# A change to a kernel

A Trainium2 kernel in raw Bass. Each change is traced through the code before it is run; then its result is given, and at the end why.

## The inputs

From the reference program:

~~~python
kernel_name = 'mk_decoder_preln_d4_seqx_r8_1f1ff6'
~~~

The reference program's inputs, by name, type and shape:

~~~text
x: float32 [8, 256, 128]
ctx_1024: float32 [8, 512, 128]
mask_BxSxS2_ik1: int32 [8, 256, 512]
mask_SxS2_ik0: int32 [256, 512]
L0_attn_wq: float32 [128, 1024]
L0_attn_wk_down: float32 [128, 64]
L0_attn_wv_down: float32 [128, 64]
L0_attn_wk_up: float32 [32, 128]
L0_attn_wv_up: float32 [32, 128]
L0_attn_wo: float32 [1024, 128]
L0_xattn_w_q: float32 [128, 128]
L0_xattn_w_k: float32 [128, 128]
L0_xattn_w_v: float32 [128, 128]
L0_xattn_w_o: float32 [128, 128]
L0_ffn_gate_w: float32 [16, 128]
L0_ffn_w1: float32 [16, 128, 512]
L0_ffn_w2: float32 [16, 512, 128]
L1_attn_Wq: float32 [8, 128, 16]
L1_attn_bq: float32 [8, 16]
L1_attn_Wk: float32 [8, 128, 16]
L1_attn_bk: float32 [8, 16]
L1_attn_Wv: float32 [8, 128, 16]
L1_attn_bv: float32 [8, 16]
L1_attn_Wc2q: float32 [8, 16, 8]
L1_attn_bc2q: float32 [8, 8]
L1_attn_Wo: float32 [128, 128]
L1_attn_bo: float32 [128]
L1_attn_g1: float32 [128]
L1_attn_beta1: float32 [128]
L1_attn_g2: float32 [128]
L1_attn_beta2: float32 [128]
L1_attn_W1: float32 [128, 512]
L1_attn_b1: float32 [512]
L1_attn_Wm: float32 [512, 8]
L1_attn_bm: float32 [8]
L1_attn_Wqo: float32 [8, 512]
L1_attn_bqo: float32 [512]
L1_attn_W2: float32 [512, 128]
L1_attn_b2: float32 [128]
L1_xattn_Wq: float32 [128, 128]
L1_xattn_bq: float32 [128]
L1_xattn_Wk: float32 [128, 128]
L1_xattn_bk: float32 [128]
L1_xattn_Wv: float32 [128, 128]
L1_xattn_bv: float32 [128]
L1_xattn_Wo: float32 [128, 128]
L1_xattn_bo: float32 [128]
L1_ffn_gate_query: float32 [16, 128]
L1_ffn_log_temp: float32 []
L1_ffn_w1: float32 [16, 128, 512]
L1_ffn_b1: float32 [16, 512]
L1_ffn_w2: float32 [16, 512, 128]
L1_ffn_b2: float32 [16, 128]
L2_attn_Wq: float32 [128, 1024]
L2_attn_Wkv: float32 [128, 512]
L2_attn_Wo: float32 [1024, 128]
L2_attn_bo: float32 [128]
L2_xattn_Wq: float32 [128, 128]
L2_xattn_bq: float32 [128]
L2_xattn_Wk: float32 [128, 128]
L2_xattn_bk: float32 [128]
L2_xattn_Wv: float32 [128, 128]
L2_xattn_bv: float32 [128]
L2_ffn_gate_w: float32 [8, 128]
L2_ffn_expert_gate: float32 [8, 352, 128]
L2_ffn_expert_up: float32 [8, 352, 128]
L2_ffn_expert_down: float32 [8, 128, 352]
L2_ffn_shared_gate: float32 [352, 128]
L2_ffn_shared_up: float32 [352, 128]
L2_ffn_shared_down: float32 [128, 352]
L3_attn_Wa: float32 [3072, 128]
L3_attn_Wout_w: float32 [128, 1024]
L3_attn_Wout_b: float32 [128]
L3_xattn_Wq: float32 [128, 128]
L3_xattn_bq: float32 [128]
L3_xattn_Wk: float32 [128, 128]
L3_xattn_bk: float32 [128]
L3_xattn_Wv: float32 [128, 128]
L3_xattn_bv: float32 [128]
L3_xattn_Wo: float32 [128, 128]
L3_xattn_bo: float32 [128]
L3_ffn_router_w: float32 [32, 128]
L3_ffn_router_b: float32 [32]
L3_ffn_weights1: float32 [32, 128, 32]
L3_ffn_bias1: float32 [32, 32]
L3_ffn_weights2: float32 [32, 32, 128]
L3_ffn_bias2: float32 [32, 128]
~~~

## The kernel

This version passes the check below. Parts that the changes do not touch are left out, as marked.

~~~python
import concourse.bass as bass
from concourse import mybir
from concourse.alu_op_type import AluOpType as ALU
from contextlib import ExitStack
import numpy as np
F32 = mybir.dt.float32
BF16 = mybir.dt.bfloat16
I32 = mybir.dt.int32
U32 = mybir.dt.uint32
ACT = mybir.ActivationFunctionType
AX = mybir.AxisListType.X
P = 128
B = 8
S = 256
QT = S // P
NT = B * QT
KX = 512
EPS = 1e-5
QUARTER = 4
MAX_ROW = 72
STACK = MAX_ROW + 3
M_LATER = 2
M1_AT = 1
RING = 8
BANK = 512
MASKED_FINITE = -1e9
MASKED = -1e30
class Step:
    def __init__(self, sem, per_pass):
        self.sem, self.per_pass = sem, per_pass
    def after(self, b, k):
        return b * self.per_pass + (k + 1)
def wait_step(eng, step, b, k):
    eng.wait_ge(step.sem, step.after(b, k))
class Semaphores:
    def __init__(self, nc, ctx, prefix):
        self.nc, self.ctx, self.prefix, self.used, self.steps = nc, ctx, prefix, [], []
    def __call__(self, name):
        self.used.append(self.ctx.enter_context(self.nc.semaphore(self.prefix + name)))
        return self.used[-1]
    def step(self, name, per_pass):
        self.steps.append(Step(self(name), per_pass))
        return self.steps[-1]
    def start(self, eng):
        for step in self.steps:
            eng.sem_inc(step.sem, 1)
# ... lines 47 to 56 left out
            def _(sp):
                for first, end in runs:
                    sp.sem_clear(range(first, end))
def attention(nc, x_sb, const, w, cfg):
# ... lines 61 to 70 left out
    nkt = nkeys // P
    vcols = cfg["vcols"]
    small = hd < 32
    gh = 4 if small else hpc
    groups = H // gh
# ... lines 76 to 83 left out
    last_unit = lambda g: ((g + 1) * gh - 1) // hpu
    with ExitStack() as ctx:
        sb = lambda n, s, d=F32: ctx.enter_context(nc.sbuf_tensor(cfg["name"] + n, s, d))
        ps = lambda n, s, d=F32: ctx.enter_context(nc.psum_tensor(cfg["name"] + n, s, d))
        sem = Semaphores(nc, ctx, cfg["name"])
# ... lines 89 to 123 left out
        def source(par):
            return sources[:, par if small else 0, :] if cross else xT[:]
        if small:
# ... lines 127 to 129 left out
            q_dram = nc.dram_tensor(cfg["name"] + "q_dram", [5, P, S], BF16)
            k_dram = nc.dram_tensor(cfg["name"] + "k_dram", [3, P, nkeys], BF16)
            m_dram = nc.dram_tensor(cfg["name"] + "m_dram", [2, 3, H, S], BF16)
            one_rows = nc.dram_tensor(cfg["name"] + "one_rows", [H * nkeys], BF16)
# ... lines 134 to 148 left out
            headsT = sb("headsT", [P, S])
# ... lines 150 to 191 left out
        took = {(who, st): sem.step(f"{who}_took_{st}_", max(1, sum(i[2] == who and stage[n] == st for n, i in enumerate(items))))
                for who in ("act", "dve") for st in range(5)}
        def item(kind, which=0):
            return [n for n, i in enumerate(items) if i[0] == kind][which]
        def made(eng, b, n):
            wait_step(eng, full[stage[n]], b, sum(stage[m] == stage[n] for m in range(n + 1)))
        def taken(eng, b, n):
            key = (items[n][2], stage[n])
            wait_step(eng, took[key], b, sum((items[m][2], stage[m]) == key for m in range(n + 1)))
        def took_sem(n):
            return took[items[n][2], stage[n]].sem
# ... lines 203 to 220 left out
        exp_done = sem.step("exp_done", units)
        pv_done = sem.step("pv_done", groups)
# ... lines 223 to 227 left out
        o_done = sem.step("o_done", groups)
# ... lines 229 to 241 left out
        mask_made = sem("mask_made")
        def outputs(g, par):
            if small:
                return ps_o[:, 0, 1:2] if g == groups else ps_o[:, 0, g % 2:g % 2 + 1]
            return ps_o[:, (par * (groups + 1) + g) % 2]
        def two_back(eng, step, b):
            if not (isinstance(b, int) and b == 0):
                wait_step(eng, step, b - 1, 0)
        def order_by_parts():
            front = [("ln", 0), ("ln_rest", 0)]
            for n, it in enumerate(items):
                if it[0] == "m":
                    front.append(("negate", it[1]))
                front.append(("item", n))
            m_first = front.index(("item", item("m")))
            if halves == 2:
                front.remove(("item", item("m", 1)))
                front.insert(m_first + M_LATER, front.pop(m_first))
            rear, g, unread = [], 0, []
            for u in range(units + 4):
                if u < units:
                    rear.append(("scores", u))
                if u == 1:
                    rear.append(("project", 0))
                if u == 2:
                    rear.append(("add", 0))
                rear += [("outputs", k) for k in unread]
                unread = []
                while g < groups and last_unit(g) + 2 <= u:
                    rear.append(("values", g))
                    unread.append(g)
                    g += 1
            both = []
            for i, (kind, k) in enumerate(rear):
                both.append((kind, k, -1 if kind in ("project", "add") else 0))
                if halves == 2 and i == M1_AT:
                    both.append(("item", item("m", 1), 0))
                places = max(1, len(rear) * 9 // 10)
                both += [(f[0], f[1], 1) for j, f in enumerate(front) if min(j * places // len(front), len(rear) - 1) == i]
            return both
        def order_by_slots():
            after_scores = {0: [("negate", 1, 0), ("ln", 0, 2)], 2: [("outputs", 3, -1)], 6: [("outputs", 0, 0)],
                            8: [("negate", 0, 1)], 10: [("outputs", 1, 0)], 14: [("outputs", 2, 0)]}
            between = {1: [("item", item("m", 1), 0)], 2: [("item", item("q8"), 2)], 3: [("item", item("k"), 2)],
                       4: [("item", item("norm", 0), -1)], 5: [("item", item("norm", 1), -1)],
                       6: [("item", item("headsT"), -1)], 7: [("project", 0, -1)], 9: [("item", item("m", 0), 1)]}
            at_end = {0: [("ln_rest", 0, 2), ("stack", 3, 1)], 1: [("item", item("x"), 2), ("values", 3, -1)],
                      2: [("item", item("v"), 1)], 3: [("split", 0, 2)], 5: [("values", 0, 0)], 7: [("add", 0, -1)],
                      9: [("values", 1, 0)], 10: [("stack", 0, 2)], 11: [("stack", 1, 2)], 12: [("stack", 2, 2)],
                      13: [("values", 2, 0)]}
            first = {a: n for n, (kind, a, who) in enumerate(items) if kind == "s"}
            slots = []
            for u in range(units):
                slots.append(("scores", u, 0))
                slots += after_scores.get(u, [])
                slots.append(("item", first[u, 0], 1))
                slots += between.get(u, [])
                slots.append(("item", first[u, 1], 1))
                slots += at_end.get(u, [])
            return slots
        both = order_by_slots() if small else order_by_parts()
        furthest = 2 if small else 1
        rounds = (B - 1 - furthest) // 2
        order = [(k, off) for kind, k, off in both if kind == "item"]
        bank_of, before = {}, {}
        for pos, (n, off) in enumerate(order):
# ... lines 308 to 314 left out
        def previous(n, b):
            last_n, back = before[n]
            steps = 0
            while isinstance(b, int) and not 0 <= b - back < B:
                last_n, back = before[last_n][0], back + before[last_n][1]
                steps += 1
                if steps > 2 * len(items):
                    return None, 0
            return last_n, back
        def passes(eng, emit):
            def straight(seq):
                for kind, k, off in both:
                    if 0 <= seq + off < B:
                        emit(kind, k, seq + off, (seq + off) % 2)
            if masked and small:
                for seq in range(-furthest, B + 1):
                    straight(seq)
# ... lines 332 to 338 left out
            for seq in range(2 * rounds + 1, B + 1):
                straight(seq)
        def split(eng, name, steps, b):
            x, r, part = whole[name], rest[name], parts[name]
            zero = const["zero"][:].broadcast_to(list(x.shape))
            eng.tensor_tensor(part[:, 0, :], x[:], zero, ALU.add).then_inc(steps.sem, 1)
            wait_step(eng, steps, b, 1)
            eng.tensor_tensor(r[:], x[:], part[:, 0, :], ALU.subtract).then_inc(steps.sem, 1)
            wait_step(eng, steps, b, 2)
            eng.tensor_tensor(part[:, 1, :], r[:], zero, ALU.add).then_inc(steps.sem, 1)
            wait_step(eng, steps, b, 3)
            eng.tensor_tensor(part[:, 2, :], r[:], part[:, 1, :], ALU.subtract).then_inc(steps.sem, 1)
        with nc.Block() as block:
# ... lines 352 to 446 left out
            def _(dve):
# ... lines 448 to 457 left out
                def step(kind, k, b, par):
# ... lines 459 to 567 left out
                    if kind == "outputs" and not small:
                        g, o = k, outputs(k, par)
                        wait_step(dve, pv_done, b, g + 1)
                        dve.reciprocal(sums[:, g % 2, :], o[:, 1, :]).then_inc(sum_steps.sem, 1)
                        wait_step(dve, sum_steps, b, g + 1)
                        if g == 0:
                            wait_step(dve, y_full, b, 0)
                        dve.tensor_tensor(oT[:, g, :], o[:, 0, :], sums[:, g % 2, :], ALU.mult).then_inc(o_done.sem, 1)
                    if kind == "add":
                        wait_step(dve, y_full, b, 1)
# ... lines 578 to 588 left out
            def _(act):
                act.wait_ge(ready, n_ready)
                act.wait_ge(weights, nloads)
                def step(kind, k, b, par):
                    if kind == "item" and items[k][2] == "act":
# ... lines 594 to 597 left out
                        if kind == "x":
                            act.activation(xT[:], bank[:, 0:S], ACT.Copy).then_inc(took_sem(n), 1)
                        elif kind == "some":
                            act.activation(some_row[:], bank[:, 0:S], ACT.Copy).then_inc(took_sem(n), 1)
                        elif kind == "headsT":
                            wait_step(act, y_full, b, 0)
                            act.activation(headsT[:], bank[:, 0:S], ACT.Copy).then_inc(took_sem(n), 1)
                        elif kind == "lat":
                            act.activation(lat[:], bank[0:64, :].rearrange("p (a s) -> p a s", a=2),
                                           ACT.Copy).then_inc(took_sem(n), 1)
                        elif kind == "q8":
                            wait_step(act, q_split, b, 0)
                            if qk_bias:
                                act.activation(whole["q"][:], bank[:, 0:S], ACT.Identity, bias=b_q[:]).then_inc(
                                    took_sem(n), 1)
                            else:
                                act.activation(whole["q"][:], bank[:, 0:S], ACT.Copy).then_inc(took_sem(n), 1)
                        elif kind == "q":
                            if a == 0:
                                two_back(act, t_full, b)
# ... lines 618 to 623 left out
                            last.then_inc(took_sem(n), 1)
                        elif kind == "k":
                            if small:
                                wait_step(act, k_split, b, 0)
                            elif a == 0 and mask_each:
                                two_back(act, t_full, b)
                            k_out = whole["k"][:] if small else kT[:, par, a, :]
# ... lines 631 to 633 left out
                            else:
                                act.activation(k_out, bank[:, 0:nkeys], ACT.Copy).then_inc(took_sem(n), 1)
                        elif kind == "v":
                            if a == 0:
                                two_back(act, pv_done, b)
                            if small:
                                act.activation(v[:, par, :, :, 0:hd], bank.rearrange("p (t h d) -> p t h d", t=nkt, h=H),
                                               ACT.Copy).then_inc(took_sem(n), 1)
                            else:
                                act.activation(v[:, par].rearrange("p t c -> p (t c)")[:, a * BANK:(a + 1) * BANK], bank,
                                               ACT.Copy).then_inc(took_sem(n), 1)
                    if kind == "scores":
                        u = k
                        wait_step(act, t_full, b, u + 1)
                        if u >= 8:
                            wait_step(act, pv_done, b, ((u - 7) * hpu - 1) // gh + 1)
                        elif u == 0:
                            wait_step(act, pv_done, b, 0)
                        pt = ps_t[:, u % 2, :].rearrange("p (h c) -> p h c", h=hpu)[:, :, 0:used]
                        pr = p_ring[:, u % RING, :].rearrange("p (h c) -> p h c", h=hpu)[:, :, 0:used]
                        act.activation(pr, pt, ACT.Exp, scale=scale).then_inc(exp_done.sem, 1)
                    if kind == "outputs" and small:
                        wait_step(act, pv_done, b, k + 1)
                        if k == 0:
                            wait_step(act, full[3], b, 0)
                        act.activation(oT[:, k, :], outputs(k, par)[:, 0, :], ACT.Copy).then_inc(o_done.sem, 1)
                passes(act, step)
            @block.tensor
            def _(pe):
                pe.wait_ge(ready, n_ready)
                pe.wait_ge(weights, nloads)
                if masked and not mask_each:
                    pe.wait_ge(mask_made, 2)
                def step(kind, k, b, par):
                    if kind == "item":
                        n, it = k, items[k]
                        kind, a = it[0], it[1]
                        last_n, back = previous(n, b)
                        if last_n is not None:
                            taken(pe, b - back, last_n)
                        bank = ps_ring[:, bank_of[n], :]
                        if kind == "x":
                            wait_step(pe, ln_done, b, 3 * QT + 1)
                            for t in range(QT):
                                last = pe.transpose(bank[:, t * P:(t + 1) * P], xn[:, t, :], const["ident"][:])
                        elif kind == "some":
                            wait_step(pe, mask_steps, b, mask_steps.per_pass)
                            for t in range(QT):
                                last = pe.matmul(bank[:, t * P:(t + 1) * P], const["ones_bf"][:], some_diag[:, t, :],
                                                 start=True, stop=True)
                        elif kind == "norm":
                            wait_step(pe, o_done, b, groups)
                            for g in range(groups):
                                last = pe.transpose(bank[:, g * P:(g + 1) * P], oT[:, g, a * P:(a + 1) * P], const["ident"][:])
                        elif kind == "headsT":
                            taken(pe, b, item("norm", 1))
                            for t in range(QT):
                                last = pe.transpose(bank[:, t * P:(t + 1) * P], heads_out[:, t].rearrange("p h d -> p (h d)"),
                                                    const["ident"][:])
                        elif kind == "lat":
                            taken(pe, b, item("x"))
                            pe.matmul(bank[0:64, 0:S], w_k[:], xT[:], start=True, stop=True)
                            last = pe.matmul(bank[0:64, S:2 * S], w_v[:], xT[:], start=True, stop=True)
                        elif kind in ("q", "q8"):
                            taken(pe, b, item("x"))
                            a = a or 0
                            last = pe.matmul(bank[:, 0:S], w_q[:, a * P:(a + 1) * P], xT[:], start=True, stop=True)
                            if rope:
                                last = pe.matmul(bank[:, S:2 * S], w_qr[:, a * P:(a + 1) * P], xT[:], start=True, stop=True)
                        elif kind == "k":
                            if cross:
                                wait_step(pe, src_loaded, b, 16)
# ... lines 706 to 730 left out
                        else:
                            h, qt = a
                            if n == first_s:
# ... lines 734 to 736 left out
                                if rope:
                                    wait_step(pe, k_turned, b, 2 * nkc)
                                    wait_step(pe, qm_done, b, H)
                            if small and h % QUARTER == 0 and qt == 0:
                                wait_step(pe, stacked[h // QUARTER], b, 6 * 16)
                            queries = q_stack[0:MAX_ROW, par, h, :] if small else qm[:, par, h, :]
                            keys = k_stack[0:MAX_ROW, par, h, :] if small else kT[:, par, cfg["kchunk"](h), :]
                            for t in ([qt] if qt is not None else range(QT)):
                                seen_keys = P * (t + 1) if causal else nkeys
                                out = bank[:, 0:seen_keys] if qt is not None else bank[:, S * t:S * t + seen_keys]
                                last = pe.matmul(out, queries[:, t * P:(t + 1) * P], keys[:, 0:seen_keys], start=True,
                                                 stop=small or not masked)
                                if masked and not small:
                                    last = pe.matmul(out, const["ident_bf"][:], mask_q[:, t, :], start=False, stop=True)
                                if causal:
# ... lines 752 to 754 left out
                    if kind == "scores":
                        u = k
                        if u % (units // halves) == 0:
                            half = u // (units // halves)
                            if small and isinstance(b, int) and b == 0 and u == 0:
                                pe.wait_ge(ones_in, 6 * 16)
                            if small:
                                wait_step(pe, m_stacked[half], b, 16)
                            else:
                                taken(pe, b, item("m", half))
                        if u >= 2:
                            wait_step(pe, exp_done, b, u - 1)
                        else:
                            wait_step(pe, exp_done, b, 0)
                        for j in range(hpu):
                            h = u * hpu + j
                            for col, t, q0, nq in pieces:
                                out = ps_t[:, u % 2, j * hcols + col:j * hcols + col + nq]
                                queries = q_stack[0:STACK, par, h, :] if small else qm[:, par, h, :]
                                keys = k_stack[0:STACK, par, h, :] if small else kT[:, par, cfg["kchunk"](h), :]
                                last = pe.matmul(out, keys[:, t * P:(t + 1) * P], queries[:, q0:q0 + nq], start=True,
                                          stop=small and not masked)
                                diag = causal
                                if not small:
                                    last = pe.matmul(out, const["max_rows"][:, h, :], m_rows[:, half_of(h), par, q0:q0 + nq],
                                                     start=False, stop=not masked)
                                if masked:
                                    last = pe.matmul(out, const["ident_bf"][:], mask_k[:, par if mask_each else 0, t, q0:q0 + nq], start=False, stop=True)
                                if diag:
                                    last = pe.matmul(out[:, 0:P], const["ident_bf"][:], const["causal_k"][:], start=False,
                                                     stop=True, skip_group_check=True)
                        last.then_inc(t_full.sem, 1)
                    if kind == "values":
                        g = k
                        wait_step(pe, exp_done, b, last_unit(g) + 1)
                        if small:
                            if g == 1:
                                wait_step(pe, x_done, b, 0)
                            elif g >= 2:
                                wait_step(pe, o_done, b, g - 1)
                        elif g == 1:
                            wait_step(pe, x_done, b, 0)
                        else:
                            wait_step(pe, o_done, b, max(0, g - 1))
                        for i, (col, t, q0, nq) in enumerate(pieces):
                            for j in range(gh):
                                h = g * gh + j
                                u = h // hpu
                                c0 = (h % hpu) * hcols + col
                                prob = p_ring[:, u % RING, c0:c0 + nq]
                                if small:
                                    val, rows = v[:, par, t, h, :], slice(32 * j, 32 * j + 32)
                                else:
                                    hv = cfg["vhead"](h)
                                    val, rows = v[:, par, t, hv * hd:(hv + 1) * hd], slice(hd * j, hd * j + hd)
                                last = pe.matmul(outputs(g, par)[rows, 0, q0:q0 + nq], val, prob, start=(i == 0),
                                                 stop=(i == len(pieces) - 1), skip_group_check=True)
                        if not small:
                            for i, (col, t, q0, nq) in enumerate(pieces):
                                for j in range(gh):
                                    h = g * gh + j
                                    u = h // hpu
                                    c0 = (h % hpu) * hcols + col
                                    prob = p_ring[:, u % RING, c0:c0 + nq]
                                    last = pe.matmul(outputs(g, par)[hd * j:hd * j + hd, 1, q0:q0 + nq], const["ones"][:, 0:hd], prob,
                                                     start=(i == 0), stop=(i == len(pieces) - 1), skip_group_check=True)
                        last.then_inc(pv_done.sem, 1)
                    if kind == "project":
                        if small:
                            taken(pe, b, item("headsT"))
                            wait_step(pe, o_done, b, groups)
                        else:
                            wait_step(pe, o_done, b, groups)
                        if groups == 1:
                            wait_step(pe, x_done, b, 0)
                        for t in range(QT):
                            if small:
                                last = pe.matmul(outputs(groups, par)[:, 0, t * P:(t + 1) * P], headsT[:, t * P:(t + 1) * P],
                                                 w_o[:, 0, :], start=True, stop=True)
                                continue
                            for g in range(groups):
                                last = pe.matmul(outputs(groups, par)[:, 0, t * P:(t + 1) * P], oT[:, g, t * P:(t + 1) * P],
                                                 w_o[:, g, :], start=(g == 0), stop=(g == groups - 1))
                        last.then_inc(y_full.sem, 1)
                passes(pe, step)
        sem.clear()
def normalize_all(nc, x_sb, xn, xT, const, name, to_dram=None):
    with ExitStack() as ctx:
        sb = lambda n, s, d=F32: ctx.enter_context(nc.sbuf_tensor(name + n, s, d))
        sem = Semaphores(nc, ctx, name)
# ... lines 845 to 847 left out
        if xT is not None:
            ps_x = ctx.enter_context(nc.psum_tensor(name + "ps_x", [P, 4, BANK], F32))
        stat_steps, powered, normed = sem("stat_steps"), sem("powered"), sem("normed")
        turned, copied, stored = sem("turned"), sem("copied"), sem("stored")
        with nc.Block() as block:
            @block.vector
            def _(dve):
                for t in range(NT):
                    dve.bn_stats(stats[:, t, :], x_sb[:, t, :]).then_inc(stat_steps, 1)
                for t in range(NT):
                    dve.wait_ge(stat_steps, t + 1)
                    dve.bn_aggr(mean_var[:, t, :], stats[:, t, :]).then_inc(stat_steps, 1)
                dve.wait_ge(stat_steps, 2 * NT)
                dve.tensor_scalar(mean_var[:, :, 1], mean_var[:, :, 1], EPS, None, ALU.add).then_inc(stat_steps, 1)
                dve.wait_ge(powered, 1)
                for t in range(NT):
                    dve.tensor_scalar(xn[:, t, :], x_sb[:, t, :], mean_var[:, t, 0:1], rstd[:, t:t + 1], ALU.subtract,
                                      ALU.mult).then_inc(normed, 1)
            @block.gpsimd
            def _(pool):
                pool.wait_ge(stat_steps, 2 * NT + 1)
                pool.tensor_tensor(rstd[:], mean_var[:, :, 1], const["minus_half"][:], ALU.pow).then_inc(powered, 1)
            @block.tensor
            def _(pe):
                for t in range(NT if xT is not None else 0):
                    pe.wait_ge(normed, t + 1)
                    pe.transpose(ps_x[:, t // 4, (t % 4) * P:(t % 4 + 1) * P], xn[:, t, :], const["ident"][:]).then_inc(
                        turned, 1)
            @block.scalar
            def _(act):
                for c in range(4 if xT is not None else 0):
                    act.wait_ge(turned, 4 * (c + 1))
                    act.activation(xT[:, c * BANK:(c + 1) * BANK], ps_x[:, c, :], ACT.Copy).then_inc(copied, 1)
            @block.sync
            def _(sp):
                sem.start(sp)
                if to_dram is not None:
                    for what, dst in to_dram:
                        if what == "xn":
                            sp.wait_ge(normed, NT)
                        s = xn if what == "xn" else x_sb
                        sp.dma_start(dst.rearrange("(t p) d -> p t d", p=P), s[:]).then_inc(stored, 16)
                    sp.wait_ge(stored, 16 * len(to_dram))
        sem.clear()
def ffn_argmax_experts(nc, x_sb, const, w, cfg):
    E, HID = 32, 32
    CH = E * HID // P
    EC = P // HID
    NB = NT * P // BANK
    TB = BANK // P
    with ExitStack() as ctx:
        sb = lambda n, s, d=F32: ctx.enter_context(nc.sbuf_tensor(cfg["name"] + n, s, d))
        sem = Semaphores(nc, ctx, cfg["name"])
# ... lines 901 to 917 left out
        ps = ctx.enter_context(nc.psum_tensor(cfg["name"] + "ps", [P, 8, BANK], F32))
# ... lines 919 to 926 left out
        LOADED = 16 * len(loads)
        with nc.Block() as block:
            @block.sync
            def _(sp):
                sem.start(sp)
                for dst, s in loads:
                    sp.dma_start(dst, s).then_inc(loaded, 16)
            @block.gpsimd
            def _(pool):
                pool.memset(ohTb[:], 0.0)
                pool.memset(ohT[:], 0.0).then_inc(zeroed, 1)
# ... lines 938 to 1019 left out
def ffn_dense_experts(nc, x_sb, const, w, cfg):
    E, HID = 8, 352
    parts = [(0, P), (P, P), (2 * P, HID - 2 * P)]
    NB = NT * P // BANK
    TB = BANK // P
    U = E + 1
    with ExitStack() as ctx:
        sb = lambda n, s, d=F32: ctx.enter_context(nc.sbuf_tensor(cfg["name"] + n, s, d))
        sem = Semaphores(nc, ctx, cfg["name"])
# ... lines 1029 to 1046 left out
        comb_dram = nc.dram_tensor(cfg["name"] + "comb_dram", (NT, E, P), F32, kind="Internal").ap()
        ps = ctx.enter_context(nc.psum_tensor(cfg["name"] + "ps", [P, 8, BANK], F32))
# ... lines 1049 to 1058 left out
        LOADED = 16 * len(loads)
# ... lines 1060 to 1077 left out
                def hidden_products(dve, blk, u):
                    for i, (c0, n) in enumerate(parts):
                        k = 3 * u + i
                        wait_step(dve, g_out, blk, k + 1)
                        wait_step(dve, u_full, blk, k + 1)
                        if i == 0:
                            wait_step(dve, y_full, blk, max(0, u - 1))
                        dve.tensor_tensor(hid[0:n, u % 2, i, :], gated[0:n, k % 2, :], ps[0:n, 2 + k % 2, :], ALU.mult).then_inc(
                            h_out.sem, 1)
                link = [0]
                def chain(ins):
                    link[0] += 1
                    ins.then_inc(route, 1)
                    dve.wait_ge(route, link[0])
                def spread(a):
                    return a.rearrange("p (t a) -> p t a", a=1).broadcast_to([P, NT, E])
# ... lines 1094 to 1161 left out
                def down(blk, u):
                    wait_step(pe, h_out, blk, 3 * u + 3)
                    if u == 0:
                        wait_step(pe, y_out, blk, 0)
                    for i, (c0, n) in enumerate(parts):
                        last = pe.matmul(ps[:, 6, :], w_d[0:n, u, i, :], hid[0:n, u % 2, i, :], start=(u == 0 and i == 0),
                                         stop=(u == U - 1 and i == 2))
                    last.then_inc(y_full.sem, 1)
# ... lines 1170 to 1191 left out
def ffn_capacity_experts(nc, x_sb, const, w, cfg):
    E, HID = 16, 512
    CAP = int(1.25 * NT * P / E)
    HC = HID // P
    PLACES = E * CAP
    HALF = CAP // 2
    PT = PLACES // P
    with ExitStack() as ctx:
        sb = lambda n, s, d=F32: ctx.enter_context(nc.sbuf_tensor(cfg["name"] + n, s, d))
        sem = Semaphores(nc, ctx, cfg["name"])
# ... lines 1202 to 1207 left out
        small = sb("small", [P, 6, NT])
# ... lines 1209 to 1220 left out
        slot_dram = nc.dram_tensor(cfg["name"] + "slot_dram", (PLACES, P), F32, kind="Internal").ap()
        y_dram = nc.dram_tensor(cfg["name"] + "y_dram", (PLACES, P), F32, kind="Internal").ap()
        ps = ctx.enter_context(nc.psum_tensor(cfg["name"] + "ps", [P, 8, BANK], F32))
# ... lines 1224 to 1269 left out
                def chain(ins):
                    link[0] += 1
                    ins.then_inc(route, 1)
                    dve.wait_ge(route, link[0])
                def spread(a):
                    return a.rearrange("p (t a) -> p t a", a=1).broadcast_to([P, NT, E])
                def by_expert(a):
                    return a.rearrange("p (a e) -> p a e", a=1).broadcast_to([P, NT, E])
# ... lines 1278 to 1372 left out
def ffn_choosing_experts(nc, x_sb, const, w, cfg):
    E, HID, CAP, ROUNDS = 16, 512, int(S * 2.0 / 16), 6
    HC = HID // P
    BQ = P // CAP
    J = B // BQ
    ROWS = J * P
    with ExitStack() as ctx:
        sb = lambda n, s, d=F32: ctx.enter_context(nc.sbuf_tensor(cfg["name"] + n, s, d))
        sem = Semaphores(nc, ctx, cfg["name"])
        xn = sb("xn", [P, NT, P])
        xT = sb("xT", [P, NT * P])
        xn_dram = nc.dram_tensor(cfg["name"] + "xn_dram", (NT * P, P), F32, kind="Internal").ap()
        sum_dram = nc.dram_tensor(cfg["name"] + "sum_dram", (NT * P, P), F32, kind="Internal").ap()
# ... lines 1386 to 1409 left out
        ps = ctx.enter_context(nc.psum_tensor(cfg["name"] + "ps", [P, 8, BANK], F32))
# ... lines 1411 to 1456 left out
                def spread(a):
                    return a.rearrange("p (t a) -> p t a", a=1).broadcast_to([P, QT * B, E])
# ... lines 1459 to 1590 left out
def attention_fidelity(nc, x_sb, y_all, const, w, name):
    H, HD, NQ = 8, 16, 8
    ratio, eps_cos = 0.5, 1e-8
    QROWS = H * NQ
    with ExitStack() as ctx:
        sb = lambda n, s, d=F32: ctx.enter_context(nc.sbuf_tensor(name + n, s, d))
        sem = Semaphores(nc, ctx, name)
# ... lines 1598 to 1623 left out
        ps = ctx.enter_context(nc.psum_tensor(name + "ps", [P, 8, BANK], F32))
# ... lines 1625 to 1634 left out
        neg_done, exp_done, p_turned = sem.step("neg_done", 1), sem.step("exp_done", H), sem.step("p_turned", H)
        p_out, o_full = sem.step("p_out", H), sem.step("o_full", 2)
        sum_steps, o_done = sem.step("sum_steps", 4), sem.step("o_done", 2)
# ... lines 1638 to 1641 left out
        LOADED = 16 * len(loads)
        with nc.Block() as block:
            @block.sync
            def _(sp):
                sem.start(sp)
                for dst, s in loads:
                    sp.dma_start(dst, s).then_inc(loaded, 16)
# ... lines 1649 to 1669 left out
            def _(dve):
                dve.wait_ge(ready, 4)
                dve.wait_ge(loaded, LOADED)
                with dve.Fori(0, B) as b:
# ... lines 1674 to 1719 left out
                    def weights(h):
                        s = h % 2
                        wait_step(dve, sin_done, b, h + 1)
                        flat = lambda a: a.rearrange("p t k -> p (t k)")
                        dve.scalar_tensor_tensor(flat(fid[:, s]), flat(sine[:, s]), 0.1, flat(fid[:, s]), ALU.mult,
                                                 ALU.mult).then_inc(u_done.sem, 1)
                        wait_step(dve, u_done, b, h + 1)
                        wait_step(dve, mix_done, b, h + 1)
                        dve.tensor_tensor(z[:, h], fid[:, s], mixed[:, s], ALU.add).then_inc(z_done.sem, 1)
                        wait_step(dve, z_done, b, h + 1)
                        dve.tensor_reduce(mx[:, h, :], z[:, h], AX, ALU.max).then_inc(mx_done.sem, 1)
# ... lines 1731 to 1740 left out
                    for g in range(2):
# ... lines 1742 to 1746 left out
                        wait_step(dve, sum_steps, b, 2 * g + 2)
                        dve.tensor_tensor(oT[:, g, :], ps[:, 7 - g, 0:S], sums[:, g, :], ALU.mult).then_inc(o_done.sem, 1)
                    wait_step(dve, y_full, b, 1)
                    dve.tensor_tensor(attn[:], ps[:, 0, 0:S].rearrange("p (t d) -> p t d", t=QT), xn[:], ALU.add).then_inc(
# ... lines 1751 to 1756 left out
            def _(act):
                act.wait_ge(ready, 4)
                act.wait_ge(loaded, LOADED)
                with act.Fori(0, B) as b:
# ... lines 1761 to 1775 left out
                    for h in range(H):
                        wait_step(act, p_turned, b, max(0, h - 1))
                        for t in range(QT):
                            last = act.activation(prob[:, h % 2, t, :], z[:, h, t, :], ACT.Exp, scale=ratio,
                                                  bias=negm[:, h, t:t + 1])
                        last.then_inc(exp_done.sem, 1)
            @block.tensor
            def _(pe):
                pe.wait_ge(ready, 4)
                pe.wait_ge(loaded, LOADED)
                with pe.Fori(0, B) as b:
# ... lines 1787 to 1810 left out
                    for h in range(H):
# ... lines 1812 to 1822 left out
                        last.then_inc(s_full.sem, 1)
                    def values(g):
                        wait_step(pe, p_out, b, 4 * g + 4)
                        for t in range(QT):
                            for j in range(4):
                                last = pe.matmul(ps[32 * j:32 * j + 32, 7 - g, 0:S], v[:, t, 4 * g + j, :], probT[:, 4 * g + j, t, :],
                                                 start=(t == 0), stop=(t == QT - 1), skip_group_check=True)
                        last.then_inc(o_full.sem, 1)
                    wait_step(pe, mix_done, b, H)
                    for h in range(H):
                        wait_step(pe, exp_done, b, h + 1)
                        wait_step(pe, p_out, b, max(0, h - 1))
                        for q in range(QT):
# ... lines 1836 to 1841 left out
                    values(1)
                    wait_step(pe, o_done, b, 2)
                    for t in range(QT):
                        for g in range(2):
# ... lines 1846 to 1849 left out
def fidelity_tail(nc, x_sb, y_all, const, w, name):
    FF, NQ = 512, 8
    FC, NB = FF // P, NT * P // BANK
    TB = BANK // P
    with ExitStack() as ctx:
        sb = lambda n, s, d=F32: ctx.enter_context(nc.sbuf_tensor(name + n, s, d))
        sem = Semaphores(nc, ctx, name)
# ... lines 1857 to 1871 left out
        ps = ctx.enter_context(nc.psum_tensor(name + "ps", [P, 8, BANK], F32))
# ... lines 1873 to 1880 left out
        LOADED = 16 * len(loads)
        ROUND = 1.5 * 2.0 ** 23
        with nc.Block() as block:
            @block.sync
            def _(sp):
                sem.start(sp)
                for dst, s in loads:
                    sp.dma_start(dst, s).then_inc(loaded, 16)
            @block.vector
            def _(dve):
                def row(i, n=NT):
                    return rows[:, i:i + 1, :].broadcast_to([P, n, P])
# ... lines 1893 to 1971 left out
        sem = Semaphores(nc, ctx, name)
# ... lines 1973 to 1975 left out
            def _(dve):
                dve.tensor_tensor(n1[:], n1[:], rows[:, 2:3, :].broadcast_to([P, NT, P]), ALU.mult).then_inc(added, 1)
                dve.wait_ge(added, 1)
                dve.tensor_tensor(n1[:], n1[:], rows[:, 3:4, :].broadcast_to([P, NT, P]), ALU.add).then_inc(added, 1)
                dve.wait_ge(added, 2)
                dve.tensor_tensor(x_sb[:], x_sb[:], n1[:], ALU.add).then_inc(added, 1)
        sem.clear()
def attention_fidelity_layer(nc, x_sb, const, w, cfg):
    with nc.sbuf_tensor(cfg["name"] + "y_all", [P, NT, P], F32) as y_all:
        attention_fidelity(nc, x_sb, y_all, const, w, cfg["name"])
        fidelity_tail(nc, x_sb, y_all, const, w, cfg["name"] + "tail_")
def load_constants(nc, ctx, x_sb, x, const_in):
    const = {n: ctx.enter_context(nc.sbuf_tensor("const_" + n, list(a.shape), BF16 if n in BF16_CONSTS else F32))
             for n, a in const_in.items()}
    with ExitStack() as own:
        sem = Semaphores(nc, own, "start_")
        loaded, rounded = sem("loaded"), sem("rounded")
        wide = {n: own.enter_context(nc.sbuf_tensor("wide_" + n, list(const_in[n].shape), F32)) for n in BF16_CONSTS}
        with nc.Block() as block:
            @block.sync
            def _(sp):
                sp.dma_start(x_sb[:], x.rearrange("b (t p) d -> p (b t) d", p=P)).then_inc(loaded, 16)
                for n, a in const_in.items():
                    sp.dma_start(wide[n][:] if n in wide else const[n][:], a).then_inc(loaded, 16)
            @block.vector
            def _(dve):
                dve.wait_ge(loaded, 16 * (1 + len(const_in)))
                for n in BF16_CONSTS:
                    dve.tensor_copy(const[n][:], wide[n][:]).then_inc(rounded, 1)
        sem.clear()
    return const
def decoder(nc, x, out, const_in, layers):
    steps = {"L0f": ffn_capacity_experts, "L1f": ffn_choosing_experts, "L2f": ffn_dense_experts, "L3f": ffn_argmax_experts,
             "L1a": attention_fidelity_layer}
    with ExitStack() as ctx:
        x_sb = ctx.enter_context(nc.sbuf_tensor("x_sb", [P, NT, P], F32))
        const = load_constants(nc, ctx, x_sb, x, const_in)
        pool_dma = lambda n: ctx.enter_context(nc.semaphore(n))
# ... lines 2014 to 2018 left out
        with nc.semaphore("stored") as stored, nc.Block() as block:
            @block.sync
            def _(sp):
                sp.dma_start(out.rearrange("b (t p) d -> p (b t) d", p=P), x_sb[:]).then_inc(stored, 16)
                sp.wait_ge(stored, 16)
ORDER = ["L0a", "L0x", "L0f", "L1a", "L1x", "L1f", "L2a", "L2x", "L2f", "L3a", "L3x", "L3f"]
# ... lines 2025 to 2054 left out
def rope_table():
    d=64
    inv=(1.0/10000.0**(np.arange(0,d,2,dtype=np.float32)/d)).astype(np.float32)
    f=np.outer(np.arange(256,dtype=np.float32),inv).astype(np.float32)
    f=np.concatenate([f,f],1)
    cos,sin=np.cos(f).T.astype(np.float32),np.sin(f).T.astype(np.float32)
    sgn=np.where(np.arange(64)<32,-1,1).astype(np.float32)[:,None]
    t=np.stack([cos,sin*sgn],1)
    return np.concatenate([t,t],0)
BF16_CONSTS=('ident_bf','max_rows','causal_q','causal_k','expert_rows','before','ones_bf')
A=np.ascontiguousarray
def col(a): return A(np.reshape(a,(-1,1)))
def row(a): return A(np.reshape(a,(1,-1)))
def rows_o(wo_in_out,H,hd):
    if hd==8:
        return A(wo_in_out.reshape(128,1,128))
    return A(wo_in_out.reshape(-1,128,128).transpose(1,0,2))
def layouts(I):
    D={}
    W={}
# ... lines 2075 to 2079 left out
    T=lambda a:A(np.asarray(a).T)
# ... lines 2081 to 2137 left out
ATTENTIONS={
# ... lines 2139 to 2146 left out
def kernel(**inputs):
# ... lines 2148 to 2151 left out
    def dram(name, a):
        arrays[name] = np.ascontiguousarray(a)
        return nc.dram_tensor(name, arrays[name].shape, mybir.dt.from_np(arrays[name].dtype), kind="ExternalInput").ap()
# ... lines 2155 to 2162 left out
    out = nc.dram_tensor("out", (B, S, P), F32, kind="ExternalOutput").ap()
# ... lines 2164 to 2167 left out
~~~

## The check

Each version is built for the chip and then run in the instruction-level simulator with its race detector on. The run must end, and the outputs must be finite and agree with the reference within bounds. A version can fail by a data race, a semaphore race, a deadlock, NaN or inf, wrong values, a read of memory that it has not written, or a refusal by the build. The simulator fills memory that was never written with NaN and refuses most reads of bytes that still belong to an earlier tile.

## Change 1, to the kernel above

~~~diff
--- before.py
+++ after.py
@@ -280,15 +280,16 @@
                 both += [(f[0], f[1], 1) for j, f in enumerate(front) if min(j * places // len(front), len(rear) - 1) == i]
             return both
         def order_by_slots():
-            after_scores = {0: [("negate", 1, 0), ("ln", 0, 2)], 2: [("outputs", 3, -1)], 6: [("outputs", 0, 0)],
-                            8: [("negate", 0, 1)], 10: [("outputs", 1, 0)], 14: [("outputs", 2, 0)]}
-            between = {1: [("item", item("m", 1), 0)], 2: [("item", item("q8"), 2)], 3: [("item", item("k"), 2)],
+            after_scores = {0: [("negate", 1, 0), ("ln", 0, 2)], 3: [("outputs", 3, -1)], 7: [("outputs", 0, 0)],
+                            8: [("negate", 0, 1)], 11: [("outputs", 1, 0)], 15: [("outputs", 2, 0)]}
+            between = {1: [("item", item("m", 1), 0)], 2: [("values_second", 3, -1), ("item", item("q8"), 2)], 3: [("item", item("k"), 2)],
                        4: [("item", item("norm", 0), -1)], 5: [("item", item("norm", 1), -1)],
-                       6: [("item", item("headsT"), -1)], 7: [("project", 0, -1)], 9: [("item", item("m", 0), 1)]}
-            at_end = {0: [("ln_rest", 0, 2), ("stack", 3, 1)], 1: [("item", item("x"), 2), ("values", 3, -1)],
-                      2: [("item", item("v"), 1)], 3: [("split", 0, 2)], 5: [("values", 0, 0)], 7: [("add", 0, -1)],
-                      9: [("values", 1, 0)], 10: [("stack", 0, 2)], 11: [("stack", 1, 2)], 12: [("stack", 2, 2)],
-                      13: [("values", 2, 0)]}
+                       6: [("values_second", 0, 0), ("item", item("headsT"), -1)], 10: [("values_second", 1, 0)],
+                       14: [("values_second", 2, 0)], 8: [("project", 0, -1)], 9: [("item", item("m", 0), 1)]}
+            at_end = {0: [("ln_rest", 0, 2), ("stack", 3, 1)], 1: [("item", item("x"), 2), ("values_first", 3, -1)],
+                      2: [("item", item("v"), 1)], 3: [("split", 0, 2)], 5: [("values_first", 0, 0)], 8: [("add", 0, -1)],
+                      9: [("values_first", 1, 0)], 10: [("stack", 0, 2)], 11: [("stack", 1, 2)], 12: [("stack", 2, 2)],
+                      13: [("values_first", 2, 0)]}
             first = {a: n for n, (kind, a, who) in enumerate(items) if kind == "s"}
             slots = []
             for u in range(units):
@@ -647,7 +648,9 @@
                         wait_step(act, t_full, b, u + 1)
                         if u >= 8:
                             wait_step(act, pv_done, b, ((u - 7) * hpu - 1) // gh + 1)
-                        elif u == 0:
+                        elif small and u % gh == 0 and not (isinstance(b, int) and b == 0):
+                            wait_step(act, pv_done, b - 1, (u + RING) // gh + 1)
+                        elif u == 0 and not small:
                             wait_step(act, pv_done, b, 0)
                         pt = ps_t[:, u % 2, :].rearrange("p (h c) -> p h c", h=hpu)[:, :, 0:used]
                         pr = p_ring[:, u % RING, :].rearrange("p (h c) -> p h c", h=hpu)[:, :, 0:used]
@@ -784,19 +787,23 @@
                                     last = pe.matmul(out[:, 0:P], const["ident_bf"][:], const["causal_k"][:], start=False,
                                                      stop=True, skip_group_check=True)
                         last.then_inc(t_full.sem, 1)
-                    if kind == "values":
+                    if kind in ("values", "values_first", "values_second"):
                         g = k
-                        wait_step(pe, exp_done, b, last_unit(g) + 1)
-                        if small:
+                        key_tiles = {"values": range(nkt), "values_first": (0, 1), "values_second": (2, 3)}[kind]
+                        if kind != "values_second":
+                            wait_step(pe, exp_done, b, last_unit(g) + 1)
+                        if small and kind != "values_second":
                             if g == 1:
                                 wait_step(pe, x_done, b, 0)
-                            elif g >= 2:
-                                wait_step(pe, o_done, b, g - 1)
-                        elif g == 1:
+                            if g >= 1:
+                                wait_step(pe, o_done, b, g)
+                        elif not small and g == 1:
                             wait_step(pe, x_done, b, 0)
-                        else:
+                        elif not small:
                             wait_step(pe, o_done, b, max(0, g - 1))
                         for i, (col, t, q0, nq) in enumerate(pieces):
+                            if small and i not in key_tiles:
+                                continue
                             for j in range(gh):
                                 h = g * gh + j
                                 u = h // hpu
@@ -818,11 +825,15 @@
                                     prob = p_ring[:, u % RING, c0:c0 + nq]
                                     last = pe.matmul(outputs(g, par)[hd * j:hd * j + hd, 1, q0:q0 + nq], const["ones"][:, 0:hd], prob,
                                                      start=(i == 0), stop=(i == len(pieces) - 1), skip_group_check=True)
-                        last.then_inc(pv_done.sem, 1)
+                        if kind != "values_first":
+                            last.then_inc(pv_done.sem, 1)
                     if kind == "project":
                         if small:
                             taken(pe, b, item("headsT"))
-                            wait_step(pe, o_done, b, groups)
+                            if isinstance(b, int) and b == B - 1:
+                                wait_step(pe, o_done, b, groups)
+                            else:
+                                wait_step(pe, o_done, b + 1, 1)
                         else:
                             wait_step(pe, o_done, b, groups)
                         if groups == 1:
~~~

### Trace

**Step 1. The hunks in order.**
- `order_by_slots`, `after_scores`: outputs 3, 0, 1, 2 go from units 2, 6, 10, 14 to units 3, 7, 11, 15.
- `between` and `at_end`: each `values` is split into `values_first` (end of units 1, 5, 9, 13) and `values_second` (middle of units 2, 6, 10, 14). `project` and `add` go from unit 7 to unit 8.
- ACT, exp: the wait that guards `p_ring` in units 0 to 7 changes from `pv_done, b, 0` at u=0 to `pv_done, b - 1, (u + RING) // gh + 1` at u=0 and u=4.
- PE, values: key tiles (0,1) and (2,3); `o_done, b, g` for g>=1; filter on `i`.
- PE: `pv_done` is incremented except after `values_first`.
- PE, project: waits `o_done, b + 1, 1`, or `o_done, b, groups` at b = B-1.

**Step 2. Shapes.** The slot table names items `first[u, 0]` and `first[u, 1]` for each unit, so a unit is one head: hpu=1, units=16, gh=4, groups=4. `bank.rearrange("p (t h d) -> ...", t=nkt, h=H)` fills a 512-column bank with hd=8 and H=16, so nkt=4. `Step.after(b,k)` is b*per_pass+k+1, and `start` adds 1, so the wait means k increments of pass b.

**Step 3. Could `values_second` have no matmul, or the wrong ones?** The line that builds `pieces` is left out. With four key tiles and queries of S columns there is one piece per tile, i=0..3. First takes i=0,1 with `start` at 0; second takes i=2,3 with `stop` at 3. All four products are made and `last` is bound. For layers that are not small, the filter needs `small` and does nothing, and the two `elif not small` arms keep the old waits: g==1 waits `x_done`, the others `o_done, max(0, g-1)`.

**Step 4. Can something clear or disturb the open accumulation?** Between first(0) at the end of unit 5 and second(0) in unit 6, PE issues scores 6 (`ps_t`) and an s item (`ps_ring`). The pairs 9/10, 13/14 and 1/2 are alike. On PE the users of `ps_o` are values and project, and project is in unit 8, outside every pair. The Trainium skill says that a `first_mm` matmul clears only its own bank and quadrants, so the partial sum keeps its bits. `skip_group_check=True` is on these matmuls.

**Step 5. `p_ring`, eight slots.** Group g reads slots of units 4g..4g+3.
- b=0, u=0..7: first use, no wait needed.
- b=3, u=0: wait value 2*4+3+1=12, one of them from `start`, so 11 increments: groups 0 to 2 of pass 2. Slots 0..3 held units 8..11, group 2. Closed for u=0..3 by ACT's order.
- u=4: (12)//4+1=4, value 13, all of pass 2. Slots 4..7 held units 12..15, group 3. Closed.
- u=8: `((1)-1)//4+1`=1, group 0 done; u=12: 2, group 1 done. Unchanged.

The increment sits on the last matmul of the second half; the skill's TensorE page says matmuls complete in program order, so it covers the first half too.

**Step 6. Deadlock through those waits?** Exp 4 of b needs values_second(3) of b-1, which PE issues in unit 2. That needs exp units of b-1 and outputs 2 of b-1 (ACT, unit 15 of the pass before). Exp 8 needs second(0) in unit 6, exp 12 needs second(1) in unit 10, exp 0 needs second(2) in unit 14. All precede. PE runs at most two scores ahead: scores u waits exp u-2, so PE reaches each of these.

**Step 7. `ps_o`, assuming the strict case that both halves share a bank.** Its allocation is left out. Does PE write while ACT or DVE reads?
- first(1), end of unit 9: `o_done, b, 1` means outputs 0 done (ACT, unit 7), and `x_done, b, 0` means add of b-1 done (DVE, unit 8).
- first(2), unit 13: outputs 0 and 1 done (unit 11).
- first(3), unit 1 of the next slot pass: outputs 0..2 done (unit 15).
- first(0), unit 5: no `o_done` wait. Earlier, outputs 3 came before exp 3 on ACT, so `exp_done, b, 4` covered it; now it comes after exp 3 and that cover is gone. What orders it? PE's norm 0 of b-1 is in unit 4, and it has `wait_step(pe, o_done, b, groups)`: outputs 3 of b-1 done before PE reaches unit 5. Both carry offset -1, so they appear in the same passes. Closed.

**Step 8. Project.** It writes half 1. Formerly `taken(headsT)` followed outputs 0 on ACT (unit 6 both, outputs first). Now the headsT copy precedes outputs 0 (unit 7), so project could overlap ACT's read of half 0. The new wait `o_done, b+1, 1` has value (b+1)*4+2: all of b and outputs 0 of b+1. That covers half 1's old reader as well. b=6: value 30, reached in seq 7. b=7, at seq 8: no pass 8 exists, but `b == B - 1` is chosen if b is an int; `for seq in range(2 * rounds + 1, B + 1): straight(seq)` with rounds=2 gives ints 5..8. Closed. Some loop lines of `passes` are left out, but they precede seq 5.

**Step 9. Cycle round project?** PE in unit 8 waits ACT outputs 0, which waits `pv_done` 1 (second(0), unit 6) and `full[3]` of earlier passes (norms, units 4 and 5; even headsT is in unit 6). ACT's exp 7 needs scores 7. Nothing there needs add or project of this slot. DVE's add in unit 8 comes after its item for `first[8, 1]`, which PE issues just after project; no circle. ACT's outputs 1 reads half 1 only after values 1, which waits `x_done`, so it cannot meet DVE's add.

**Step 10. `oT`, `headsT`, `v`.** Outputs 3 (unit 3) precedes the norms' reads. Outputs 0 of the next pass is later than before and keeps `full[3]`. The ACT copy to `headsT` waits `y_full, b, 0`, all earlier projects. `v` for seq+1 is written at the end of unit 2 behind `two_back(act, pv_done, b)`, all of pass seq-1; second(3) is in the middle of unit 2, before PE's item v. Closed.

**Step 11. Item order and bookkeeping.** Items keep their relative order, so `bank_of` and `before` are the same. `pv_done` still gets four increments a pass, in order 3 (b-1), 0, 1, 2. DVE, pool and SP bodies are partly left out; the printed ones react to unchanged kinds.

**Step 12. Weighing.** No fault is met. The riskiest accesses are first(0)'s write beside ACT's later outputs 3, closed by norm's `o_done` wait, and project beside outputs 0, closed by `wait_step(pe, o_done, b + 1, 1)`. What remains is the unprinted `pieces` and DVE lines. The forecast is a pass.

Verdict before the run: it passes the check (chance of passing: 88 in 100).

### Result

The version passed the check. It also gave the right result on a Trainium2 chip.

## Why change 1 passed

A near version failed with a data race:

~~~text
PsumBankConflict: PSUM bank conflict (core 0): Activation READ(L0x_ps_o) and the earlier PE WRITE(L0x_ps_o) both use PSUM bank 7, partitions 0-31, and nothing orders them: the earlier instruction is PE instruction #1487 and engine Activation is only synchronized with PE instructions through #1484.
Prior Instruction I-4958 :  PE Matmult out=[dt.float32@L0x_ps_o_set+384:[[512, 128], [1, 128]]] in=[dt.float32@L0x_w_o_set:[[128, 128], [1, 128]], dt.float32@L0x_headsT_set+128:[[256, 128], [1, 128]]] start_tensor_calc=True stop_tensor_calc=True tile_size=(128, 128) tile_position=(0, 0)  update:S[L0x_y_full]++1
[cut]
~~~

From that version to this one:

~~~diff
--- before.py
+++ after.py
@@ -286,7 +286,7 @@
                        4: [("item", item("norm", 0), -1)], 5: [("item", item("norm", 1), -1)],
                        6: [("values_second", 0, 0), ("item", item("headsT"), -1)], 10: [("values_second", 1, 0)],
-                       14: [("values_second", 2, 0)], 7: [("project", 0, -1)], 9: [("item", item("m", 0), 1)]}
+                       14: [("values_second", 2, 0)], 8: [("project", 0, -1)], 9: [("item", item("m", 0), 1)]}
             at_end = {0: [("ln_rest", 0, 2), ("stack", 3, 1)], 1: [("item", item("x"), 2), ("values_first", 3, -1)],
-                      2: [("item", item("v"), 1)], 3: [("split", 0, 2)], 5: [("values_first", 0, 0)], 7: [("add", 0, -1)],
+                      2: [("item", item("v"), 1)], 3: [("split", 0, 2)], 5: [("values_first", 0, 0)], 8: [("add", 0, -1)],
                       9: [("values_first", 1, 0)], 10: [("stack", 0, 2)], 11: [("stack", 1, 2)], 12: [("stack", 2, 2)],
                       13: [("values_first", 2, 0)]}
@@ -831,5 +831,8 @@
                         if small:
                             taken(pe, b, item("headsT"))
-                            wait_step(pe, o_done, b, groups)
+                            if isinstance(b, int) and b == B - 1:
+                                wait_step(pe, o_done, b, groups)
+                            else:
+                                wait_step(pe, o_done, b + 1, 1)
                         else:
                             wait_step(pe, o_done, b, groups)
~~~

The weakest place is `project`. It writes `outputs(groups, par)`, half 1 of `ps_o`, while ACT's `outputs` 0 of the next pass reads half 0. The message puts these accesses in PSUM bank 7, and the skill's PSUM page makes two engines on one bank and quadrant a collision even at disjoint columns.

The near version had `project` in unit 7, beside `("outputs", 0, 0)`, and besides the `headsT` copy waited only for `o_done, b, groups`, which covers pass b and not `outputs` 0 of b+1. Its PE write at `L0x_ps_o_set+384` reads `L0x_headsT_set+128` and increments `L0x_y_full`, so it is the second product of `project`. The ACT instruction is not printed in full, but in the printed code ACT reads `ps_o` only in `outputs`, and it is `outputs` 0: `outputs` 3 of b is covered by `o_done, b, groups`, and `outputs` 1 waits for a `pv_done` that PE raises after `project`. ACT was synchronized only through #1484, the write is #1487; the three PE instructions from #1485 on fit one `first[7, 0]` product and the two of `project`, so #1484 fits the last product of `scores` 7, for which exp 7 waits.

This version waits `wait_step(pe, o_done, b + 1, 1)`, value (b+1)*4+2, so that read has finished before `project` writes. The move to unit 8 alone would not order them: of the exps `scores` 8 waits only through exp 6, and `outputs` 0 follows exp 7 (not run). `outputs` 1 follows through `pv_done`, behind `values_first` 1, which waits for `x_done` and thus for `add`. Before the change, `outputs` 0 stood ahead of ACT's `headsT` copy, and `taken(pe, b, item("headsT"))` covered it.

The trace in hindsight. The forecast was right. Step 8 decided it: it saw that the `headsT` copy now precedes `outputs` 0, and that `o_done, b + 1, 1` restores the order; its value 30 for b=6 recounts as 7*4+2. Step 7 assumed that both halves share a bank; the near version's message supports this with bank 7. Its closing of `values_first` 0 through the norm wait in unit 4 holds. Steps 3 and 11 rested on the unprinted `pieces` and DVE lines, step 9 on the unprinted stage numbers behind `full[3]`, step 8 partly on unprinted loop lines. The simulator pass and the right result on the chip agree with those assumptions.

To carry over. When a reader of a shared PSUM bank is moved later on its engine, list each access by another engine to any column of that bank and check that a wait still covers the moved read, above all where a copy behind it on the same queue had covered it only by order.
